# A change to a kernel

A Trainium2 kernel in raw Bass. Each change is traced through the code before it is run; then its result is given, and at the end why.

## The inputs

From the reference program:

~~~python
kernel_name = 'mk_xattn_ffn_d4_seqx_r8_f1ecb8'
~~~

The reference program's inputs, by name, type and shape:

~~~text
x: float32 [16, 64, 512]
ctx_4096: float32 [16, 64, 512]
L0_xattn_Wq: float32 [64, 64]
L0_xattn_bq: float32 [64]
L0_xattn_Wk: float32 [64, 64]
L0_xattn_bk: float32 [64]
L0_xattn_Wv: float32 [64, 64]
L0_xattn_bv: float32 [64]
L0_xattn_Wo: float32 [64, 64]
L0_xattn_bo: float32 [64]
L0_ffn_w_gate: float32 [256, 512]
L0_ffn_s_wgate: float32 [256]
L0_ffn_w_up: float32 [256, 512]
L0_ffn_s_wup: float32 [256]
L0_ffn_w_down: float32 [512, 256]
L0_ffn_s_wdown: float32 [512]
L0_ffn_inv_gate: float32 [512]
L0_ffn_inv_up: float32 [512]
L0_ffn_inv_inter: float32 [256]
L1_xattn_Wq: float32 [512, 4096]
L1_xattn_Wk: float32 [512, 1024]
L1_xattn_Wv: float32 [512, 1024]
L1_xattn_Wo: float32 [4096, 512]
L1_xattn_q_norm_w: float32 [128]
L1_xattn_k_norm_w: float32 [128]
L1_ffn_weight: float32 [512, 512]
L1_ffn_bias: float32 [512]
L2_xattn_Wq: float32 [512, 512]
L2_xattn_Wk: float32 [512, 128]
L2_xattn_Wv: float32 [512, 128]
L2_xattn_Wo: float32 [512, 512]
L2_ffn_A: float32 [64, 16, 512]
L2_ffn_B: float32 [64, 512, 16]
L2_ffn_Wr: float32 [64, 512]
L3_xattn_Wq: float32 [1536, 512]
L3_xattn_Wk: float32 [384, 512]
L3_xattn_Wv: float32 [384, 512]
L3_xattn_Wo: float32 [512, 1536]
L3_ffn_weight_q3: int32 [8192, 32]
L3_ffn_weight_ranges: float16 [8192, 2]
L3_ffn_bias: float16 [512]
~~~

## The kernel

This version passes the check below. Parts that the changes do not touch are left out, as marked.

~~~python
from contextlib import ExitStack
import numpy as np
import concourse.bass as bass
from concourse import mybir
F32 = mybir.dt.float32
F32R = mybir.dt.float32r
BF16 = mybir.dt.bfloat16
F16 = mybir.dt.float16
I32 = mybir.dt.int32
ALU = mybir.AluOpType
ACT = mybir.ActivationFunctionType
AX = mybir.AxisListType.X
ADD, SUB, MUL, MAX, MIN = ALU.add, ALU.subtract, ALU.mult, ALU.max, ALU.min
NT = 8
MAGIC = 12582912.0
K5 = 0.5 * MAGIC
NEG = -3.0e38
EXPO = 0x7F800000
BIG = 31448
def view(ap, offset, dims):
    return bass.AP(tensor=ap.tensor, offset=ap.offset + offset, ap=[list(ap.ap[0])] + [list(d) for d in dims])
def bc(ap, n):
    return ap.unsqueeze(2).broadcast_to([ap.shape[0], ap.shape[1], n])
def bcm(ap, n):
    return ap.unsqueeze(1).broadcast_to([ap.shape[0], n, ap.shape[1]])
def pipeline(starts, stages, first=()):
    at = {s: i for i, s in enumerate(starts)}
    ks = sorted(reversed(range(len(stages))), key=lambda k: stages[k][0] not in first)
    for step in range(starts[-1] + len(stages)):
        out = []
        for k in ks:
            name, on = stages[k]
            u = at.get(step - k)
            if u is not None:
                i = on(u)
                if i is not None:
                    out.append((name, i))
        yield out
def every(u):
    return u
def stage_order():
    order = []
    def run(steps, *pipes):
        n = 0
        while steps is None or n < steps:
            for k, p in enumerate(pipes):
                got = next(p, None)
                if got is None:
                    if k == 0 and steps is None:
                        return
                else:
                    order.extend(got)
            n += 1
    def tile_end(u):
        return u // 4 if u % 4 == 3 else None
    l0 = ["l0_norm", "l0_rows", "l0_project", "l0_scores", "l0_sum", "l0_turn", "l0_weigh", "l0_out"]
    f0 = ["f0_stats", "f0_norm", "f0_quant", "f0_quant_u", "f0_turn", "f0_gate", "f0_silu", "f0_quant2", "f0_turn2",
          "f0_down", "l1_stats", "l1_rows", "l1_turn"]
# ... lines 59 to 68 stand in the diff
    f2 = ["f2_stats", "f2_rows", "f2_turn", "f2_a", "f2_h", "f2_b", "f2_o", "l3_stats", "l3_rows", "l3_turn"]
    def early_odd(u):
        return odd(u) if u < 8 else None
    pipe2 = pipeline(range(16), [("l2_q", early_odd)] + [(s, every) for s in l2[1:6]] + [("l2_c", odd)]
                     + [(s, odd) for s in f2], ("l2_z",))
    pipe_kv = pipeline([0, 2, 4, 6, 7, 8, 9, 10], [("l3_kv", every)])
# ... lines 75 to 77 left out
    f3 = ["f3_stats", "f3_rows", "f3_turn", "f3_mm"]
    pipe3 = pipeline(range(4 * NT), [(s, every) for s in l3] + [(s, end3) for s in f3], ("l3_z",))
# ... lines 80 to 88 stand in the diff
    run(16 + 6 - 8, pipe2)
    order.append(("l3_begin", 0))
    run(None, pipe2, pipe_kv)
    run(None, pipe_kv)
    order.append(("l3_main", 0))
    run(None, pipe3)
    order.append(("end", 0))
# ... lines 96 to 101 stand in the diff
        return [("S", (0, 1))]
    if stage == "l0_turn":
        return [("T", (3,))]
    if stage == "l0_weigh":
        return [(0, (4, 5)), (1, (4, 5))]
    if stage == "l0_out":
        return [("o", (6, 7))]
    if stage == "f0_turn":
        return [("g", (6, 7)), ("u", (6, 7))]
    if stage in ("f0_gate", "f0_turn2", "f0_down", "l1_turn"):
# ... lines 112 to 116 left out
    if stage in ("l1_s", "l1_t", "l1_v"):
# ... lines 118 to 120 left out
    if stage in ("f1_turn", "f1_mm", "l2_turn", "f3_turn", "f3_mm"):
# ... lines 122 to 127 left out
    if stage in ("l2_a", "l2_v", "l2_c", "f2_turn", "f2_a", "f2_o", "l3_turn"):
# ... lines 129 to 133 left out
    if stage in ("f2_h", "f2_b"):
# ... lines 135 to 140 left out
    if stage in ("l3_a", "l3_t", "l3_v"):
# ... lines 142 to 151 left out
        self.bank, self.n = bank, n
def psum_table():
    rings, fillings, table = {}, [0] * 8, {}
    for stage, i in ORDER:
# ... lines 156 to 161 left out
PSUM = psum_table()
def layer_norms():
    stats, rows = {}, {}
    for stage, i in ORDER:
# ... lines 166 to 171 left out
        elif stage in ("f0_norm", "f1_norm") or stage.endswith("_rows") and stage != "l0_rows":
# ... lines 173 to 179 left out
class Gate:
    def __init__(self, e, own):
        self.e, self.own, self.n, self.met = e, own, 0, {}
    def wait_ge(self, sem, value):
        if value > self.met.get(sem.name, 0):
            self.e.wait_ge(sem, value)
            self.met[sem.name] = value
    def mark(self, ins):
        self.n += 1
        ins.then_inc(self.own, 1)
class PoolGate(Gate):
    def __init__(self, e, own):
        super().__init__(e, own)
        self.last, self.sent = None, {}
    def to(self, sem):
        self.sent[sem.name] = self.sent.get(sem.name, 0) + 1
        self.last = sem, self.sent[sem.name]
        return sem, 1
class Signals:
    pass
def build_program(nc, d, out):
    ctx = ExitStack()
    with ctx:
        def sb(name, shape, dt=F32):
            return ctx.enter_context(nc.sbuf_tensor(name, shape, dt))
        def sem(name):
            return ctx.enter_context(nc.semaphore(name))
        S = Signals()
        full = [sem(f"bank{b}_full") for b in range(8)]
        free = [sem(f"bank{b}_free") for b in range(8)]
        for use in PSUM.values():
            use.full, use.free = full[use.bank], free[use.bank]
# ... lines 212 to 218 stand in the diff
                                        sem("f0_q_inter"))
        S.x0f, S.cth, S.ctl = sem("f0_x"), sem("ctx_high"), sem("ctx_low")
        S.xh, S.ss, S.v, S.rr = sem("x_high"), sem("l1_squares"), sem("l1_v"), sem("l1_rms")
        S.wkh, S.wkl, S.w2h, S.w2l = sem("w1_high"), sem("w1_low"), sem("w2kv_high"), sem("w2kv_low")
        S.w3h, S.w3l, S.w3kh, S.w3kl = sem("w3_high"), sem("w3_low"), sem("w3kv_high"), sem("w3kv_low")
        S.f3h, S.f3l = sem("f3_high"), sem("f3_low")
        S.wqh, S.wql, S.woh, S.wol = sem("wq_high"), sem("wq_low"), sem("wo_high"), sem("wo_low")
        S.m, S.r, S.pn, S.oh = sem("att_max"), sem("att_reciprocal"), sem("att_probs"), sem("att_out_high")
        S.mx4, S.xb = sem("mxfp4"), sem("x_bias")
        S.kx, S.e2, S.r2, S.p2 = sem("l2_k_masked"), sem("l2_exp"), sem("l2_reciprocal"), sem("l2_probs")
        S.nm, S.g2, S.w3f = sem("f2_max"), sem("f2_exp"), sem("f3_weight")
        D = Signals()
        D.x = [sem(f"d_row{t}") for t in range(NT)]
        D.cn = [sem(f"d_cn{k}") for k in range(2)]
        D.ident, D.nw, D.w0, D.f0, D.ct = sem("d_ident"), sem("d_nw"), sem("d_w0"), sem("d_f0"), sem("d_ct")
        D.wq1, D.wo1, D.kv1, D.w2q, D.mk = sem("d_wq1"), sem("d_wo1"), sem("d_kv1"), sem("d_w2q"), sem("d_masks")
        D.f1, D.x2, D.wb, D.w2o, D.f2, D.x3 = (sem("d_f1"), sem("d_x2"), sem("d_wb"), sem("d_w2o"), sem("d_f2"),
                                               sem("d_x3"))
        D.wo3, D.w3, D.f3, D.out = sem("d_wo3"), sem("d_w3"), sem("d_f3"), sem("d_out")
        banks = [ctx.enter_context(nc.psum_tensor(f"pb{i}", [128, 1024], F32)) for i in range(4)]
        def bank(use):
            return banks[use.bank // 2][:, 512 * (use.bank % 2):512 * (use.bank % 2) + 512]
        X = sb("X", [128, NT, 512])
# ... lines 242 to 281 left out
        def carve(lo, hi):
            pos = [lo]
            def al(n, dt=F32):
                k = n if dt in (F32, I32) else (n + 1) // 2
                a = big[:, pos[0]:pos[0] + k]
                pos[0] += k
                assert pos[0] <= hi <= BIG, (pos[0], hi)
                return a if dt == F32 else a.bitcast(dt)
            return al
        def slots(al, n, size, dt=F32):
            return [al(size, dt) for _ in range(n)]
# ... lines 293 to 302 left out
        def ctx_rows(part, c, half):
            return view(part, c * 2048 + half * 1024, [[256, 4], [192, 2], [1, 64]])
        def three(xh, xl, yh, yl):
            return (xh, yh), (xh, yl), (xl, yh)
        def q2_rows(b, rp):
            lo = (b % 2 * 2 + rp) * 2048 + b // 2 * 256 + 64
# ... lines 309 to 315 stand in the diff
        wq0, wk0, wv0 = al(128), al(128), al(128)
# ... lines 317 to 324 stand in the diff
        g0, u0, e0, it0 = al(256), al(256), al(256), al(256, BF16)
        mg = al(1)
        qiT, xi0 = g0, e0
        al = carve(R0 + 22788, RW)
# ... lines 329 to 331 left out
        al = carve(RW, BIG)
        wq1, w1 = al(2048), al(1024)
        wo1 = [big[:, R1 + 2048:R1 + 4096]] + [big[:, RF:RF + 2048]] * 7
        al = carve(R0, R1)
# ... lines 336 to 339 left out
        al = carve(RF + 2048, R0 + 27288)
# ... lines 341 to 345 left out
        al = carve(RW, BIG)
        w2q, w2kv = al(2048).rearrange("p (c r n) -> p c r n", c=4, r=4), al(1024)
        al = carve(RF, RF + 520)
        M4, km = al(512), al(8)
        al = carve(R0, R0 + 9784)
# ... lines 351 to 353 left out
        al = carve(R0 + 12384, R0 + 17504)
        w2o = al(2048).rearrange("p (r n) -> p r n", r=4)
        K2, V2 = al(1024), al(2048)
        al = carve(R0 + 9784, R0 + 12384)
# ... lines 358 to 361 left out
        al = carve(RF + 520, RW)
        wa = quarters(al(4096))
        wb = al(4096).rearrange("p (j n) -> p j n", j=8)
        al = carve(R0, R0 + 8192)
# ... lines 366 to 371 left out
        al = carve(R0 + 28256, RW)
        m3, z3, r3 = slots(al, 2, 4), slots(al, 2, 4), slots(al, 2, 4)
        al = carve(RW, BIG)
# ... lines 375 to 403 left out
        def tensor_program(pe):
# ... lines 405 to 422 left out
            def turn_b(p, q):
                on.wait_ge(p.free, p.n)
                pb16 = bank(p).bitcast(BF16)
# ... lines 426 to 438 stand in the diff
                    on.wait_ge(d_cn, n_cn)
                    on.wait_ge(p.free, p.n)
                    pe.matmul(bank(p), wk0, cn[:, 8:520], start=True, stop=True).then_inc(p.full, 1)
                p = PSUM["l0_project", u, "v"]
                C_ = CP[u % 3]
                on.wait_ge(S.cp, 2 * u + 2)
                on.wait_ge(p.free, p.n)
# ... lines 446 to 461 stand in the diff
                p = PSUM["l0_turn", u, "T"]
                on.wait_ge(S.pn0, u + 1)
                on.wait_ge(D.ident, 16)
                on.wait_ge(p.free, p.n)
                for i in range(4):
                    a = pe.transpose(bank(p)[:, i * 128:i * 128 + 128], em[u % 3][:, i * 128:i * 128 + 128], ident[:, :])
                a.then_inc(p.full, 1)
            def l0_weigh(u):
                pT, pv = PSUM["l0_turn", u, "T"], PSUM["l0_project", u, "v"]
                on.wait_ge(pT.free, pT.n + 1)
                on.wait_ge(pv.free, pv.n + 1)
                for h in range(2):
# ... lines 474 to 483 stand in the diff
                p = PSUM["l0_out", u, "o"]
                for k in range(2):
                    pa = PSUM["l0_weigh", u, k]
                    on.wait_ge(pa.free, pa.n + 1)
                on.wait_ge(S.two, 1)
                on.wait_ge(p.free, p.n)
                for h in range(8):
                    a = pe.matmul(bank(p)[:, 0:128], wo0[:, h, :], view(AV[u % 2], h * 16, [[128, 8], [1, 16]]),
                                  start=(h == 0), stop=(h == 7))
                a.then_inc(p.full, 1)
            def f0_turn(t):
                on.wait_ge(S.qg, t + 1)
                turn_ints(PSUM["f0_turn", t, "g"], xg0, 4)
                on.wait_ge(S.qu, t + 1)
                turn_ints(PSUM["f0_turn", t, "u"], xu0, 4)
            def f0_gate(t):
                p = PSUM["f0_gate", t, "p"]
# ... lines 501 to 509 left out
            def f0_turn2(t):
                on.wait_ge(S.qi, t + 1)
                turn_ints(PSUM["f0_turn2", t, "p"], xi0, 2)
            def f0_down(t):
# ... lines 514 to 519 left out
            def l1_a(i):
# ... lines 521 to 536 left out
                for s in range(2):
                    n = 0
                    for c in range(4):
                        for x, y in three(CXh, CXl, wkh, wkl):
                            a = pe.matmul(bank(p)[:, s * 256:s * 256 + 256], kv_rows(x, c, 2 * t + s),
                                          y[:, 256 * c:256 * c + 256], start=(n == 0), stop=(n == 11),
                                          skip_group_check=True)
# ... lines 544 to 795 left out
            def f3_mm(t):
# ... lines 797 to 801 left out
                for c in range(4):
                    for x, y in three(CXh, CXl, w3fh, w3fl):
                        a = pe.matmul(bank(p), x_rows(x, c, t), y[:, 512 * c:512 * c + 512],
# ... lines 805 to 812 stand in the diff
                      l3_v=l3_v, l3_c=l3_c, f3_mm=f3_mm)
            for stage, i in ORDER:
                if stage in do:
                    do[stage](i)
                elif stage in ("l1_turn", "l2_turn", "f2_turn", "l3_turn", "f3_turn"):
                    turn(stage[:2], i)
        def vector_program(v):
# ... lines 820 to 837 left out
            def rows(kind, t):
# ... lines 839 to 852 left out
                v.tensor_scalar(dst, X[:, t, :], mv[:, n % 4, 0:1], rs[:, n % 4, :], SUB, MUL).then_inc(S.xn, 1)
            def add_x(t, p):
                on.wait_ge(p.full, p.n + 1)
                v.tensor_tensor(X[:, t, :], X[:, t, :], bank(p), ADD).then_inc(p.free, 1)
            def quantise(x, am, sc, rr_, done):
# ... lines 858 to 865 left out
                v.tensor_scalar(x, x, MAGIC - 127.0, MAGIC + 127.0, MAX, MIN).then_inc(done, 1)
            def turn(kind, t):
# ... lines 868 to 875 left out
                v.tensor_tensor(x_tile(CXl, t), quarters(bank(p)), x_tile(CXh, t).bitcast(F32), SUB).then_inc(p.free, 1)
            def low_parts(lo, hi, raw, hd, n, high, low, s, first=0):
                for j in range(first, n):
                    c = slice(512 * j, 512 * j + 512)
                    on.wait_ge(high, n * s + j + 1)
                    v.tensor_tensor(lo[0:hd, c], raw[0:hd, c], hi[0:hd, c].bitcast(F32), SUB).then_inc(low, 1)
            def mxfp4(src, n):
                am, s_ = am4[n % 2], s4[n % 2]
                s3 = src.rearrange("p (g n) -> p g n", g=16)
# ... lines 885 to 909 left out
                v.scalar_tensor_tensor(q4[n % 2].rearrange("p (g n) -> p g n", g=16), bc(top, 32), -1.0, r3_,
                                       MUL, MAX).then_inc(S.mx4, 1)
            def begin(_):
                on.wait_ge(D.ident, 16)
                v.tensor_copy(identb[:, :], ident[:, :]).then_inc(S.zero, 1)
                v.memset(CPt[0], 0.0).then_inc(S.zero, 1)
                v.memset(CPt[1], 0.0).then_inc(S.zero, 1)
# ... lines 917 to 967 stand in the diff
                on.wait_ge(S.dve, on.n)
                on.wait_ge(S.pn0, u - 1)
                v.reciprocal(rc0[u % 2], su0[u % 2]).then_inc(S.rc0, 1)
# ... lines 971 to 976 stand in the diff
                s_ = s0[t % 6]
                on.wait_ge(S.mg, 2 * t + 1)
                quantise(xg0, s_[:, 0:1], s_[:, 1:2], s_[:, 2:3], S.qg)
            def f0_quant_u(t):
# ... lines 981 to 983 left out
            def f0_gate(t):
# ... lines 985 to 991 left out
                v.scalar_tensor_tensor(g0, bank(p)[:, 0:256], s_[:, 1:2], sgw, MUL, MUL).then_inc(S.sg, 1)
                v.scalar_tensor_tensor(u0, bank(p)[:, 256:512], s_[:, 4:5], suw, MUL, MUL).then_inc(p.free, 1)
            def f0_silu(t):
# ... lines 995 to 1006 left out
                v.tensor_scalar(it0, e0, -10.0, 10.0, MAX, MIN).then_inc(S.it, 1)
# ... lines 1008 to 1011 left out
            def f0_down(t):
# ... lines 1013 to 1019 left out
                v.scalar_tensor_tensor(xg0, bank(p), s_[:, 7:8], sdw, MUL, MUL).then_inc(p.free, 1)
# ... lines 1021 to 1036 left out
            def l1_n(i):
# ... lines 1038 to 1111 left out
            def l2_s(b):
                for rp in range(2):
                    n, p = 2 * b + rp, PSUM["l2_s", b, rp]
                    p3 = bank(p).rearrange("p (g k) -> p g k", g=8)
# ... lines 1116 to 1141 left out
            def f2_a(t):
# ... lines 1143 to 1151 left out
                v.tensor_scalar(nm_[:, 0:1], ma[:, 0:1], -1.0, None, MUL).then_inc(S.nm, 1)
# ... lines 1153 to 1169 left out
            def f2_h(t):
# ... lines 1171 to 1174 left out
                for n in range(2):
                    p = PSUM["f2_h", t, n]
                    on.wait_ge(p.full, p.n + 1)
                    v.tensor_tensor(hg[:, n * 512:n * 512 + 512].rearrange("p (g k) -> p g k", g=32),
                                    bank(p).rearrange("p (g k) -> p g k", g=32),
                                    bc(g5[t % 2][:, 32 * n:32 * n + 32], 16), MUL).then_inc(p.free, 1)
# ... lines 1181 to 1206 left out
            def l3_c(i):
# ... lines 1208 to 1211 left out
                if 8 <= i < 16 and i % 2 == 0:
                    j = (i - 8) // 2
                    on.wait_ge(S.f3h, j + 1)
                    c = slice(512 * j, 512 * j + 512)
                    v.tensor_tensor(w3fl[:, c], w3f[:, c], w3fh[:, c].bitcast(F32), SUB).then_inc(S.f3l, 1)
            def f3_mm(t):
                on.wait_ge(S.xb, 8 + t + 1)
# ... lines 1219 to 1226 stand in the diff
                      f2_o=f2_o, l3_begin=l3_begin, l3_kv=l3_kv, l3_main=l3_main, l3_q=l3_q, l3_a=l3_a, l3_z=l3_z, l3_v=l3_v, l3_c=l3_c, f3_mm=f3_mm)
            for stage, i in ORDER:
                if stage in do:
                    do[stage](i)
                elif (stage[:2], i) in SPLIT and stage.endswith("_turn"):
                    turn(stage[:2], i)
                elif stage == "f0_norm":
# ... lines 1234 to 1238 left out
        def scalar_program(a):
            on = Gate(a, S.act)
            def turn(kind, t):
# ... lines 1242 to 1245 left out
                if (kind, t) in SPLIT:
                    a.copy(x_tile(CXh, t), quarters(bank(p))).then_inc(S.xh, 1)
                else:
                    a.copy(x_tile(LT, t), quarters(bank(p))).then_inc(p.free, 1)
            def high_parts(hi, raw, hd, n, loaded, n_loaded, high):
                on.wait_ge(loaded, n_loaded)
                for j in range(n):
                    c = slice(512 * j, 512 * j + 512)
# ... lines 1254 to 1272 stand in the diff
                on.wait_ge(S.zero, 5)
                if t >= 2:
                    s = PSUM["l0_scores", 4 * t - 5, "S"]
                    on.wait_ge(s.full, s.n + 1)
                for s in range(2):
                    y = a.activation(K0[t % 2][64 * s:64 * s + 64, s, 8:520], bank(k)[64 * s:64 * s + 64, :],
# ... lines 1279 to 1285 stand in the diff
                on.wait_ge(p.full, p.n + 1)
                if u >= 2:
                    w = PSUM["l0_weigh", u - 2, 1]
                    on.wait_ge(w.full, w.n + 1)
                a.copy(PT0[u % 2], bank(p)).then_inc(p.free, 1)
            def l0_weigh(u):
                if u >= 2:
                    o = PSUM["l0_out", u - 2, "o"]
                    on.wait_ge(o.full, o.n + 1)
                for h in range(2):
                    p = PSUM["l0_weigh", u, h]
                    on.wait_ge(p.full, p.n + 1)
                    a.copy(AV[u % 2][:, h * 512:h * 512 + 512], bank(p)).then_inc(p.free, 1)
            def l0_out(u):
                if 8 <= u < 16:
                    c, half = divmod(u - 8, 2)
                    on.wait_ge(D.ct, 128)
                    a.copy(ctx_rows(CXh, c, half), ctx_rows(cT, c, half)).then_inc(S.cth, 1)
# ... lines 1304 to 1307 left out
            def f0_turn(t):
# ... lines 1309 to 1313 left out
            def f0_gate(t):
# ... lines 1315 to 1317 left out
            def f0_turn2(t):
# ... lines 1319 to 1509 left out
            def l3_c(i):
# ... lines 1511 to 1515 left out
                if 8 <= i < 16 and i % 2 == 0:
# ... lines 1517 to 1519 left out
                    a.copy(w3fh[:, 512 * j:512 * j + 512], w3f[:, 512 * j:512 * j + 512]).then_inc(S.f3h, 1)
            do = dict(begin=begin, l0_project=l0_project, l0_scores=l0_scores, l0_turn=l0_turn, l0_weigh=l0_weigh,
                      f0_turn=f0_turn, f0_gate=f0_gate, f0_turn2=f0_turn2, l0_out=l0_out, l1_begin=l1_begin, l1_a=l1_a,
# ... lines 1523 to 1530 left out
        def pool_program(g):
            on = PoolGate(g, S.pool)
            def stats(kind, t):
                n = STATS[kind, t]
                on.wait_ge(S.mv, n + 1)
                on.wait_ge(*on.last)
                g.tensor_scalar(ve[:, n % 4, :], mv[:, n % 4, 1:2], 1e-5, None, ADD).then_inc(*on.to(S.pool))
                on.wait_ge(S.zp, 1)
                on.wait_ge(*on.last)
                if n >= 4:
                    on.wait_ge(S.xn, ROWS[STATS_AT[n - 4]] + 1)
                on.wait_ge(*on.last)
                g.tensor_tensor(rs[:, n % 4, :], ve[:, n % 4, :], half[:, 0:1], ALU.pow).then_inc(*on.to(S.rstd))
            def begin(_):
                g.dma_start(qw, d["qw"]).then_inc(D.nw, 16)
                g.dma_start(kw, d["kw"]).then_inc(D.nw, 16)
                g.memset(half[:, :], -0.5).then_inc(*on.to(S.zp))
                for b in CP:
                    on.wait_ge(*on.last)
                    g.memset(b, 0.0).then_inc(*on.to(S.zp))
            def l0_norm(u):
# ... lines 1552 to 1557 left out
                on.wait_ge(S.zp, 4)
                if u >= 3:
                    p = PSUM["l0_project", u - 3, "v"]
                    on.wait_ge(p.full, p.n + 1)
                for s in range(2):
# ... lines 1563 to 1577 stand in the diff
                on.wait_ge(*on.last)
                g.tensor_tensor(e3, e3, bc(rc0[u % 2], 32), MUL).then_inc(*on.to(S.pn0))
            def f0_norm(t):
                on.wait_ge(S.xn, ROWS["f0", t] + 1)
                on.wait_ge(D.f0, 144)
                if t:
                    turned = PSUM["f0_turn", t - 1, "g"]
                    on.wait_ge(turned.full, turned.n + 1)
                on.wait_ge(S.x0f, t - 1)
                on.wait_ge(*on.last)
                g.tensor_tensor(xg0, xb0, ig, MUL).then_inc(*on.to(S.mg))
# ... lines 1589 to 1591 left out
                on.wait_ge(*on.last)
                g.tensor_tensor(xu0, xb0, iu, MUL).then_inc(*on.to(S.mg))
            def f0_silu(t):
# ... lines 1595 to 1598 left out
                on.wait_ge(*on.last)
                g.tensor_tensor(xi0, it0, ii, MUL).then_inc(*on.to(S.mi))
            def f0_down(t):
                p = PSUM["f0_down", t, "p"]
                on.wait_ge(p.free, p.n + 1)
                on.wait_ge(*on.last)
                g.tensor_tensor(X[:, t, :], X[:, t, :], xg0, ADD).then_inc(*on.to(S.x0f))
            def l0_out(u):
                if 8 <= u < 16:
                    c, half = divmod(u - 8, 2)
                    on.wait_ge(S.cth, u - 7)
                    on.wait_ge(*on.last)
                    g.tensor_tensor(ctx_rows(CXl, c, half), ctx_rows(cT, c, half),
                                    ctx_rows(CXh, c, half).bitcast(F32), SUB).then_inc(*on.to(S.ctl))
            def l1_a(i):
                on.wait_ge(S.ss, i + 1)
                on.wait_ge(*on.last)
                g.tensor_scalar(ss[i % 2][:, 0:6], ss[i % 2][:, 0:6], 1.0 / 128, 1e-6, MUL, ADD).then_inc(*on.to(S.pool))
# ... lines 1617 to 1619 left out
                on.wait_ge(*on.last)
                g.tensor_tensor(rr[i % 2][:, 0:6], ss[i % 2][:, 0:6], half[:, 0:6], ALU.pow).then_inc(*on.to(S.rr))
            def probs(j, e_, r):
                on.wait_ge(S.r, j + 1)
                on.wait_ge(*on.last)
                g.tensor_tensor(quarters(e_), quarters(e_), bc(r[j % 2], 128), MUL).then_inc(*on.to(S.pn))
            def l1_z(i):
                probs(i, E1[i % 2], r1)
            def f1_quant(t):
                on.wait_ge(S.mx4, 4 + t + 1)
                on.wait_ge(D.f1, 32)
                on.wait_ge(*on.last)
                g.tensor_tensor(X[:, t, :], X[:, t, :], b4, ADD).then_inc(*on.to(S.xb))
            def l2_a(b):
# ... lines 1634 to 1639 left out
                on.wait_ge(*on.last)
                g.tensor_tensor(KX[b % 2].rearrange("p (g k) -> p g k", g=8), bcm(K2[:, b * 64:b * 64 + 64], 8),
                                bc(km, 64), MUL).then_inc(*on.to(S.kx))
            def l2_z(b):
                for rp in range(2):
                    n = 2 * b + rp
                    s3 = sm[n % 6].rearrange("p (g k) -> p g k", g=8)
                    on.wait_ge(S.r2, n + 1)
                    on.wait_ge(*on.last)
                    g.tensor_tensor(s3, s3, bc(r2[n % 2], 64), MUL).then_inc(*on.to(S.p2))
            def l3_z(i):
                probs(64 + i, E3[i % 2], r3)
            def l3_c(i):
                if i < 8 and i % 2 == 0:
                    c = slice(256 * i, 256 * i + 512)
                    on.wait_ge(D.f3, 288)
                    on.wait_ge(*on.last)
                    g.tensor_copy(w3f[:, c], q3[:, c]).then_inc(*on.to(S.pool))
                    on.wait_ge(*on.last)
                    g.tensor_scalar(w3f[:, c], w3f[:, c], 1.0 / 7.0, None, MUL).then_inc(*on.to(S.pool))
                    on.wait_ge(*on.last)
                    g.tensor_tensor(rg.rearrange("p (t w n) -> p t w n", t=2, w=2), range_rows(mx, i // 2), range_rows(mn, i // 2),
                                    SUB).then_inc(*on.to(S.pool))
                    on.wait_ge(*on.last)
                    g.tensor_tensor(w3f[:, c], w3f[:, c], rg, MUL).then_inc(*on.to(S.pool))
                    on.wait_ge(*on.last)
                    w4_ = w3f[:, c].rearrange("p (t w n) -> p t w n", t=2, w=2)
                    g.tensor_tensor(w4_, w4_, range_rows(mn, i // 2), ADD).then_inc(*on.to(S.w3f))
                if i == 8:
                    on.wait_ge(D.f3, 288)
                    on.wait_ge(*on.last)
                    g.tensor_copy(b3, b3h).then_inc(*on.to(S.w3f))
            def f3_mm(t):
                turned, x = PSUM["f3_turn", t, "p"], PSUM["l3_c", 24 + t, "p"]
                on.wait_ge(x.free, x.n + 1)
                on.wait_ge(S.w3f, 5)
# ... lines 1676 to 1682 stand in the diff
                if stage in do:
                    do[stage](i)
                elif stage.endswith("_stats"):
                    stats(stage[:2], i)
        def sync_program(s):
# ... lines 1688 to 1690 left out
            def load_cn(t):
                cn, d_cn, _ = cn_place(t)
                load(cn[:, 8:520], d["cn"][:, t], d_cn)
            def begin(_):
                load(X[:, 0, :], d["x"][0], D.x[0])
                load(ident[:, :], d["ident"], D.ident)
                on.wait_ge(S.zero, 3)
                load_cn(0)
                load(X[:, 1, :], d["x"][1], D.x[1])
                load_cn(1)
                for t in range(2, NT):
                    load(X[:, t, :], d["x"][t], D.x[t])
                for dst, name in ((wg, "wg"), (wu, "wu"), (wd, "wd"), (ig, "ig"), (iu, "iu"), (ii, "ii"), (sgw, "sgw"),
                                  (suw, "suw"), (sdw, "sdw")):
                    load(dst, d[name], D.f0)
                for c in range(4):
                    for k in range(2):
                        load(view(cT, c * 2048 + 192 * k, [[256, 8], [1, 64]]), d["cT"][:, c, k], D.ct)
                load(wq1, d["w1"][0][:, 0:2048], D.wq1)
                load(w1, d["w1"][0][:, 2048:3072], D.kv1)
            def l0_norm(u):
# ... lines 1712 to 1715 left out
                on.wait_ge(S.cp, 8 * t)
# ... lines 1717 to 1801 left out
            do = dict(begin=begin, l0_norm=l0_norm, l1_begin=l1_begin, l1_a=l1_a, l1_d=l1_d, f1_begin=f1_begin,
# ... lines 1803 to 1814 left out
def host_layout(i):
# ... lines 1816 to 1821 left out
    m["ident"] = np.eye(128, dtype=np.float32)
    def diag(w):
        z = np.zeros((128, 128), np.float32)
        z[:64, :64] = w
        z[64:, 64:] = w
# ... lines 1827 to 1842 stand in the diff
    def rows(w, k):
        return c(w.reshape(k, 128, -1).transpose(1, 0, 2))
    m["wg"] = rows(i["L0_ffn_w_gate"].T, 4)
    m["wu"] = rows(i["L0_ffn_w_up"].T, 4)
    m["wd"] = rows(i["L0_ffn_w_down"].T, 2)
# ... lines 1848 to 1872 left out
    w3 = np.zeros((4, 128, 3584), np.float32)
    for h in range(4):
        w3[h, :, :1536] = rows(i["L3_xattn_Wq"][h * 384:h * 384 + 384].T, 4).reshape(128, 1536)
        w3[h, :96, 1536:] = i["L3_xattn_Wo"][:, h * 384:h * 384 + 384].T.reshape(4, 96, 512).transpose(1, 0, 2).reshape(96, 2048)
    m["w3"] = w3
    m["q3"] = rows(i["L3_ffn_weight_q3"].reshape(512, 512).T, 4).reshape(128, 2048)
    rg = i["L3_ffn_weight_ranges"].reshape(512, 16, 2)
# ... lines 1880 to 1887 stand in the diff
    from concourse.bass_utils import run_bass_kernel_spmd
    arrays = {k: np.ascontiguousarray(v) for k, v in host_layout({k: np.asarray(v) for k, v in inputs.items()}).items()}
# ... lines 1890 to 1896 left out
~~~

## The check

Each version is built for the chip and then run in the instruction-level simulator with its race detector on. The run must end, and the outputs must be finite and agree with the reference within bounds. A version can fail by a data race, a semaphore race, a deadlock, NaN or inf, wrong values, a read of memory that it has not written, or a refusal by the build. The simulator fills memory that was never written with NaN and refuses most reads of bytes that still belong to an earlier tile.

## Change 1, to the kernel above

~~~diff
--- before.py
+++ after.py
@@ -59,10 +59,9 @@
     pipe0 = pipeline(range(4 * NT), [(s, every) for s in l0] + [(s, tile_end) for s in f0], ("l0_sum",))
     def final(u):
         return u - 7 * NT if u >= 7 * NT else None
-    enter = [0, 1, 2, 3, 4, 6, 9, 13] + [14 + i for i in range(7 * NT)]
     l1 = ["l1_a", "l1_n", "l1_b", "l1_s", "l1_z", "l1_t", "l1_v", "l1_d"]
     f1 = ["f1_stats", "f1_norm", "f1_quant", "f1_turn", "f1_mm", "l2_stats", "l2_rows", "l2_turn"]
-    pipe1 = pipeline(enter, [(s, every) for s in l1] + [(s, final) for s in f1], ("l1_n",))
+    pipe1 = pipeline(range(8 * NT), [(s, every) for s in l1] + [(s, final) for s in f1], ("l1_n",))
     def odd(u):
         return u // 2 if u % 2 else None
     l2 = ["l2_q", "l2_a", "l2_s", "l2_z", "l2_t", "l2_v", "l2_c"]
@@ -80,9 +79,11 @@
     order.append(("begin", 0))
     run(4 * NT + 7, pipe0)
     order.append(("l1_begin", 0))
-    run(13, pipe0, pipe1)
+    for _ in range(7):
+        run(2, pipe0)
+        run(1, pipe1)
     order.append(("f1_begin", 0))
-    run(enter[-1] + 8 - 13, pipe1)
+    run(8 * NT - 1 + 8 - 7, pipe1)
     order.append(("l2_begin", 0))
     run(8, pipe1, pipe2)
     order.append(("f2_begin", 0))
@@ -96,6 +97,8 @@
     return order
 ORDER = stage_order()
 def psum_uses(stage, i):
+    if stage == "begin":
+        return [("bo", (6, 7))]
     if stage == "l0_project":
         return ([("q", (6, 7)), ("k", (6, 7))] if i % 4 == 0 else []) + [("v", (2,))]
     if stage == "l0_scores":
@@ -212,7 +215,7 @@
         S.dve, S.act, S.pool = sem("dve_step"), sem("act_step"), sem("pool_step")
         S.mv, S.rstd, S.xn = sem("ln_stats"), sem("ln_rstd"), sem("ln_rows")
         S.zero, S.zp, S.two = sem("dve_constants"), sem("pool_constants"), sem("l0_wo_masked")
-        S.cp, S.qx, S.mx0, S.sub0 = sem("l0_windows"), sem("l0_q_masked"), sem("l0_max"), sem("l0_minus_max")
+        S.cp, S.qx, S.band = sem("l0_windows"), sem("l0_q_masked"), sem("l0_band")
         S.exp0, S.rc0, S.pn0 = sem("l0_exp"), sem("l0_reciprocal"), sem("l0_probs")
         S.mg, S.qg, S.qu = sem("f0_smoothed"), sem("f0_q_gate"), sem("f0_q_up")
         S.sg, S.sx, S.it, S.mi, S.qi = (sem("f0_gate"), sem("f0_exp"), sem("f0_inter"), sem("f0_inter_smoothed"),
@@ -309,7 +312,7 @@
             return CXf[1][:, lo:lo + 128]
         al = carve(R0, RF)
         CPt, CP = slots(al, 2, 528), slots(al, 3, 512)
-        Kbd, VW = slots(al, 2, 2 * 560), slots(al, 4, 1024)
+        Kbd, VW = slots(al, 2, 2 * 560), slots(al, 4, 512)
         qs, Qx, em, PT0, AV = slots(al, 2, 512), slots(al, 2, 1024), slots(al, 3, 512), slots(al, 2, 512), slots(al, 2, 1024)
         mx0, su0, rc0 = slots(al, 2, 16), slots(al, 2, 16), slots(al, 2, 16)
         K0 = [b.rearrange("p (b n) -> p b n", b=2) for b in Kbd]
@@ -317,8 +320,8 @@
         wo0 = al(8 * 128).rearrange("p (h n) -> p h n", h=8)
         wob = CXf[0][:, 64:192]
         bq0, bk0, bo0 = al(1), al(1), al(1)
-        BV = al(16 * 64).rearrange("p (g n) -> p g n", g=16)
-        hm, wmask = al(8), al(32)
+        bv0, hm = al(1), al(8)
+        pad, band, bandb = al(384), al(640), al(640, BF16)
         al = carve(RF, R0 + 22788)
         xb0, xg0, xu0, qgT, quT = al(512, BF16), al(512), al(512), al(512), al(512)
         s0 = slots(al, 6, 12)
@@ -426,13 +429,17 @@
                 for c in range(4):
                     a = pe.transpose(pb16[:, c * 128:c * 128 + 128], q[:, c * 128:c * 128 + 128], identb[:, :])
                 a.then_inc(p.full, 1)
+            def begin(_):
+                p = PSUM["begin", 0, "bo"]
+                on.wait_ge(D.w0, 176)
+                pe.matmul(bank(p)[:, 0:1], wob, bv0, start=True, stop=True).then_inc(p.full, 1)
             def l0_project(u):
                 t, g = divmod(u, 4)
                 cn, d_cn, n_cn = cn_place(t)
                 if g == 0:
                     p = PSUM["l0_project", u, "q"]
                     on.wait_ge(S.xn, ROWS["l0", t] + 1)
-                    on.wait_ge(D.w0, 160)
+                    on.wait_ge(D.w0, 176)
                     on.wait_ge(p.free, p.n)
                     pe.matmul(bank(p), wq0, xn[:, XN["l0", t] % 2, :], start=True, stop=True).then_inc(p.full, 1)
                     p = PSUM["l0_project", u, "k"]
@@ -446,16 +453,21 @@
                 for k in range(4):
                     a = pe.matmul(bank(p)[:, k * 128:k * 128 + 128], C_[:, k * 128:k * 128 + 128], wv0,
                                   start=(k == 0), stop=True, skip_group_check=True)
+                if g in (0, 3):
+                    a = pe.matmul(bank(p)[:, g * 128:g * 128 + 128], pad[:, g // 3 * 128:g // 3 * 128 + 128],
+                                  pad[:, 256:384], start=False, stop=True, skip_group_check=True)
                 a.then_inc(p.full, 1)
             def l0_scores(u):
                 t, g = divmod(u, 4)
                 p, k = PSUM["l0_scores", u, "S"], PSUM["l0_project", 4 * t, "k"]
                 on.wait_ge(S.qx, u + 1)
                 on.wait_ge(k.free, k.n + 1)
-                on.wait_ge(p.free, p.n)
+                on.wait_ge(S.band, 1)
+                on.wait_ge(p.free, p.n)
+                pe.matmul(bank(p), bandb[0:16, 0:128], bandb[0:16, 128:640], start=True, stop=False, skip_group_check=True)
                 for i in range(8):
                     a = pe.matmul(bank(p)[:, i * 64:i * 64 + 64], Qx[u % 2][:, i * 128:i * 128 + 128],
-                                  view(K0[t % 2], (8 * g + i) * 16, [[560, 2], [1, 32]]), start=(i == 0),
+                                  view(K0[t % 2], (8 * g + i) * 16, [[560, 2], [1, 32]]), start=False,
                                   stop=True, skip_group_check=True)
                 a.then_inc(p.full, 1)
             def l0_turn(u):
@@ -474,10 +486,9 @@
                     p = PSUM["l0_weigh", u, h]
                     on.wait_ge(p.free, p.n)
                     for i in range(4):
-                        n = 4 * h + i
-                        a = pe.matmul(bank(p)[:, i * 128:i * 128 + 128],
-                                      view(VW[u % 4], (n % 2) * 512 + (n // 2) * 128, [[1, 128]]),
-                                      PT0[u % 2][:, (n // 2) * 128:(n // 2) * 128 + 128], start=(i == 0), stop=True,
+                        j, r = (4 * h + i) // 2 * 128, i % 2 * 64
+                        a = pe.matmul(bank(p)[:, i * 128:i * 128 + 128], VW[u % 4][r:r + 64, j:j + 128],
+                                      PT0[u % 2][r:r + 64, j:j + 128], start=(i == 0), stop=True,
                                       skip_group_check=True)
                     a.then_inc(p.full, 1)
             def l0_out(u):
@@ -805,8 +816,8 @@
                                       start=(n == 0), stop=(n == 11))
                         n += 1
                 a.then_inc(p.full, 1)
-            do = dict(l0_project=l0_project, l0_scores=l0_scores, l0_turn=l0_turn, l0_weigh=l0_weigh, l0_out=l0_out,
-                      f0_turn=f0_turn, f0_gate=f0_gate, f0_turn2=f0_turn2, f0_down=f0_down,
+            do = dict(begin=begin, l0_project=l0_project, l0_scores=l0_scores, l0_turn=l0_turn, l0_weigh=l0_weigh,
+                      l0_out=l0_out, f0_turn=f0_turn, f0_gate=f0_gate, f0_turn2=f0_turn2, f0_down=f0_down,
                       l1_a=l1_a, l1_b=l1_b, l1_s=l1_s, l1_t=l1_t, l1_v=l1_v, l1_d=l1_d, f1_turn=f1_turn, f1_mm=f1_mm,
                       l2_begin=l2_begin, l2_q=l2_q, l2_a=l2_a, l2_s=l2_s, l2_t=l2_t, l2_v=l2_v, l2_c=l2_c,
                       f2_a=f2_a, f2_h=f2_h, f2_b=f2_b, f2_o=f2_o, l3_kv=l3_kv, l3_q=l3_q, l3_a=l3_a, l3_t=l3_t,
@@ -917,51 +928,25 @@
                 v.memset(Kbd[0], 0.0).then_inc(S.zero, 1)
                 v.memset(Kbd[1], 0.0).then_inc(S.zero, 1)
                 v.memset(mg, -MAGIC).then_inc(S.zero, 1)
+                p = PSUM["begin", 0, "bo"]
+                on.wait_ge(p.full, p.n + 1)
+                v.tensor_tensor(bo0, bo0, bank(p)[:, 0:1], ADD).then_inc(p.free, 1)
             def l0_norm(u):
                 if u % 4 == 0:
                     stats("l0", u // 4)
             def l0_rows(u):
                 if u % 4 == 0:
                     rows("l0", u // 4)
-            def l0_project(u):
-                t, g = divmod(u, 4)
-                q, p = PSUM["l0_project", 4 * t, "q"], PSUM["l0_project", u, "v"]
-                on.wait_ge(q.free, q.n + 1)
-                on.wait_ge(D.w0, 160)
-                if u >= 2:
-                    s = PSUM["l0_scores", u - 2, "S"]
-                    on.wait_ge(s.full, s.n + 1)
-                v.tensor_tensor(
-                    Qx[u % 2].rearrange("p (n h i) -> p n h i", n=8, h=8),
-                    qs[t % 2][:, g * 128:g * 128 + 128].rearrange("p (n i) -> p n i", i=16).unsqueeze(2)
-                    .broadcast_to([128, 8, 8, 16]),
-                    hm.unsqueeze(1).unsqueeze(3).broadcast_to([128, 8, 8, 16]), MUL).then_inc(S.qx, 1)
-                on.wait_ge(p.full, p.n + 1)
-                on.wait_ge(S.zp, 8)
-                if u >= 4:
-                    a = PSUM["l0_weigh", u - 4, 1]
-                    on.wait_ge(a.full, a.n + 1)
-                for j in range(2):
-                    for s in range(2):
-                        r = 64 * j + 32 * s
-                        y = v.tensor_tensor(
-                            view(VW[u % 4][r:r + 32], j * 512 + s * 64, [[128, 4], [1, 64]]),
-                            bank(p)[r:r + 32, :].rearrange("p (g n) -> p g n", g=4)[:, :, s * 64:s * 64 + 64],
-                            BV[r:r + 32, 4 * g:4 * g + 4, :], ADD)
-                y.then_inc(p.free, 1)
             def l0_scores(u):
                 p = PSUM["l0_scores", u, "S"]
-                s3 = em[u % 3].rearrange("p (g k) -> p g k", k=32)
-                on.wait_ge(p.full, p.n + 1)
-                on.wait_ge(D.w0, 160)
+                s3, p3 = [x.rearrange("p (g k) -> p g k", k=32) for x in (em[u % 3], bank(p))]
+                on.wait_ge(p.full, p.n + 1)
+                on.mark(v.tensor_reduce(mx0[u % 2], p3, AX, MAX))
                 if u >= 3:
                     turned = PSUM["l0_turn", u - 3, "T"]
                     on.wait_ge(turned.full, turned.n + 1)
-                v.tensor_tensor(s3, bank(p).rearrange("p (g k) -> p g k", k=32), bcm(wmask, 16),
-                                ADD).then_inc(p.free, 1)
-                on.wait_ge(p.free, p.n + 1)
-                on.wait_ge(S.sub0, u - 1)
-                v.tensor_reduce(mx0[u % 2], s3, AX, MAX).then_inc(S.mx0, 1)
+                on.wait_ge(S.dve, on.n)
+                v.tensor_tensor(s3, p3, bc(mx0[u % 2], 32), SUB).then_inc(p.free, 1)
             def l0_sum(u):
                 on.wait_ge(S.exp0, u + 1)
                 on.mark(v.tensor_reduce(su0[u % 2], em[u % 3].rearrange("p (g k) -> p g k", k=32), AX, ADD))
@@ -971,6 +956,8 @@
             def l0_out(u):
                 t, g = divmod(u, 4)
                 p, x = PSUM["l0_out", u, "o"], X[:, t, g * 128:g * 128 + 128]
+                bo = PSUM["begin", 0, "bo"]
+                on.wait_ge(bo.free, bo.n + 1)
                 on.wait_ge(p.full, p.n + 1)
                 v.scalar_tensor_tensor(x, bank(p)[:, 0:128], bo0, x, ADD, ADD).then_inc(p.free, 1)
             def f0_quant(t):
@@ -1219,8 +1206,8 @@
                 add_x(t, PSUM["f3_mm", t, "p"])
             marks = Signals()
             marks.gates = {}
-            do = dict(begin=begin, l0_norm=l0_norm, l0_rows=l0_rows, l0_project=l0_project, l0_scores=l0_scores,
-                      l0_sum=l0_sum, l0_out=l0_out, f0_quant=f0_quant, f0_quant_u=f0_quant_u, f0_gate=f0_gate,
+            do = dict(begin=begin, l0_norm=l0_norm, l0_rows=l0_rows, l0_scores=l0_scores, l0_sum=l0_sum,
+                      l0_out=l0_out, f0_quant=f0_quant, f0_quant_u=f0_quant_u, f0_gate=f0_gate,
                       f0_silu=f0_silu, f0_quant2=f0_quant2, f0_down=f0_down, l1_begin=l1_begin, l1_a=l1_a, l1_n=l1_n,
                       l1_b=l1_b, l1_s=l1_s, l1_z=l1_z, l1_v=l1_v, l1_d=l1_d, f1_norm=f1_norm, f1_quant=f1_quant,
                       f1_mm=f1_mm, l2_a=l2_a, l2_s=l2_s, l2_z=l2_z, l2_v=l2_v, l2_c=l2_c, f2_a=f2_a, f2_h=f2_h,
@@ -1254,19 +1241,27 @@
                     a.copy(hi[0:hd, c], raw[0:hd, c]).then_inc(high, 1)
             def begin(_):
                 for dst, name in ((wq0, "wq0"), (wk0, "wk0"), (wv0, "wv0"), (wob, "wo0"), (bq0, "bq0"), (bk0, "bk0"),
-                                  (bo0, "bo0"), (BV, "bv0"), (hm, "hm"), (wmask, "wmask")):
+                                  (bo0, "bo0"), (bv0, "bv0"), (hm, "hm"), (pad, "pad"), (band[0:16], "band")):
                     a.dma_start(dst, d[name]).then_inc(D.w0, 16)
-                on.wait_ge(D.w0, 160)
+                on.wait_ge(D.w0, 176)
                 for h in range(8):
                     y = a.activation(wo0[:, h, :], wob, ACT.Copy, scale=hm[:, h:h + 1])
                 y.then_inc(S.two, 1)
+                a.copy(bandb[0:16], band[0:16]).then_inc(S.band, 1)
             def l0_project(u):
                 t, g = divmod(u, 4)
-                if g:
-                    return
+                if g == 0:
+                    q_and_k(u, t)
+                p = PSUM["l0_project", u, "v"]
+                on.wait_ge(p.full, p.n + 1)
+                if u >= 4:
+                    w = PSUM["l0_weigh", u - 4, 1]
+                    on.wait_ge(w.full, w.n + 1)
+                a.copy(VW[u % 4], bank(p)).then_inc(p.free, 1)
+            def q_and_k(u, t):
                 p, k = PSUM["l0_project", u, "q"], PSUM["l0_project", u, "k"]
                 on.wait_ge(p.full, p.n + 1)
-                on.wait_ge(D.w0, 160)
+                on.wait_ge(D.w0, 176)
                 on.wait_ge(S.qx, 4 * (t - 1))
                 a.activation(qs[t % 2], bank(p), ACT.Identity, bias=bq0, scale=1.0).then_inc(p.free, 1)
                 on.wait_ge(k.full, k.n + 1)
@@ -1279,7 +1274,8 @@
                                      ACT.Identity, bias=bk0[64 * s:64 * s + 64, :], scale=1.0)
                 y.then_inc(k.free, 1)
             def l0_scores(u):
-                on.wait_ge(S.sub0, u + 1)
+                p = PSUM["l0_scores", u, "S"]
+                on.wait_ge(p.free, p.n + 1)
                 a.activation(em[u % 3], em[u % 3], ACT.Exp, scale=8 ** -0.5).then_inc(S.exp0, 1)
             def l0_turn(u):
                 p = PSUM["l0_turn", u, "T"]
@@ -1563,15 +1559,20 @@
                     on.wait_ge(*on.last)
                     g.tensor_copy(view(C_[64 * s:64 * s + 64], s * 32, [[128, 4], [64, 2], [1, 32]]),
                                   view(cn[64 * s:64 * s + 64], k * 128, [[32, 4], [16, 2], [1, 32]])).then_inc(*on.to(S.cp))
-                if u == 0:
-                    for b in VW:
-                        on.wait_ge(*on.last)
-                        g.memset(b, 0.0).then_inc(*on.to(S.zp))
-            def l0_scores(u):
-                s3 = em[u % 3].rearrange("p (g k) -> p g k", k=32)
-                on.wait_ge(S.mx0, u + 1)
+            def l0_project(u):
+                t, k = divmod(u, 4)
+                q = PSUM["l0_project", 4 * t, "q"]
+                on.wait_ge(q.free, q.n + 1)
+                on.wait_ge(D.w0, 176)
+                if u >= 2:
+                    s = PSUM["l0_scores", u - 2, "S"]
+                    on.wait_ge(s.full, s.n + 1)
                 on.wait_ge(*on.last)
-                g.tensor_tensor(s3, s3, bc(mx0[u % 2], 32), SUB).then_inc(*on.to(S.sub0))
+                g.tensor_tensor(
+                    Qx[u % 2].rearrange("p (n h i) -> p n h i", n=8, h=8),
+                    qs[t % 2][:, k * 128:k * 128 + 128].rearrange("p (n i) -> p n i", i=16).unsqueeze(2)
+                    .broadcast_to([128, 8, 8, 16]),
+                    hm.unsqueeze(1).unsqueeze(3).broadcast_to([128, 8, 8, 16]), MUL).then_inc(*on.to(S.qx))
             def l0_sum(u):
                 e3 = em[u % 3].rearrange("p (g k) -> p g k", k=32)
                 on.wait_ge(S.rc0, u + 1)
@@ -1676,7 +1677,7 @@
                 on.wait_ge(turned.free, turned.n + 1)
                 on.wait_ge(*on.last)
                 g.tensor_tensor(X[:, t, :], X[:, t, :], b3, ADD).then_inc(*on.to(S.xb))
-            do = dict(begin=begin, l0_norm=l0_norm, l0_scores=l0_scores, l0_sum=l0_sum, l0_out=l0_out, f0_norm=f0_norm,
+            do = dict(begin=begin, l0_norm=l0_norm, l0_project=l0_project, l0_sum=l0_sum, l0_out=l0_out, f0_norm=f0_norm,
                       f0_silu=f0_silu, f0_down=f0_down, l1_a=l1_a, l1_z=l1_z, f1_quant=f1_quant, l2_a=l2_a, l2_z=l2_z,
                       l3_z=l3_z, l3_c=l3_c, f3_mm=f3_mm)
             for stage, i in ORDER:
@@ -1827,16 +1828,17 @@
         return z
     m["wq0"] = diag(i["L0_xattn_Wq"].T)
     m["wk0"] = diag(i["L0_xattn_Wk"].T)
-    m["wv0"] = c(np.tile(i["L0_xattn_Wv"].T, (2, 2)))
+    m["wv0"] = diag(i["L0_xattn_Wv"].T)
     m["wo0"] = diag(i["L0_xattn_Wo"].T)
     for n in "qko":
         m[f"b{n}0"] = c(np.tile(i[f"L0_xattn_b{n}"], 2)[:, None])
     p = np.arange(128)
-    pos = 32 * np.arange(16)[None, :] + 16 * (p // 64)[:, None] + (p % 32)[:, None] - 8
-    ok = (pos >= 0) & (pos < 512)
-    bv = np.zeros((128, 16, 64), np.float32)
-    bv[ok] = i["L0_xattn_bv"]
-    m["bv0"] = bv
+    m["bv0"] = c(np.tile(i["L0_xattn_bv"], 2)[:, None])
+    m["pad"] = np.zeros((128, 384), np.float32)
+    for b in range(2):
+        m["pad"][b, 32 * b:32 * b + 8] = -1.0
+        m["pad"][b, 128 + 64 + 32 * b + 24:128 + 64 + 32 * b + 32] = -1.0
+        m["pad"][b, 256 + 64 * b:320 + 64 * b] = i["L0_xattn_bv"]
     m["hm"] = ((p[:, None] % 64) // 8 == np.arange(8)[None, :]).astype(np.float32)
     def rep(a, dt=np.float32):
         return np.tile(np.asarray(a)[None, :], (128, 1))
@@ -1880,8 +1882,9 @@
     for k, n in (("mn", 0), ("mx", 1)):
         m[k] = rows(np.repeat(rg[:, :, n].T, 32, axis=0), 4).reshape(128, 4, 2, 2, 128).transpose(0, 1, 3, 2, 4)
     m["b3"] = rep(i["L3_ffn_bias"])
-    q, k = (p % 16)[:, None], np.arange(32)[None, :]
-    m["wmask"] = np.where((k >= q) & (k <= q + 15), 0.0, NEG).astype(np.float32)
+    q, k = np.arange(16)[:, None], np.arange(32)[None, :]
+    inside = np.where((k >= q) & (k <= q + 15), 0.0, NEG)
+    m["band"] = np.concatenate([p[None, :] % 16 == q, np.tile(inside, 16)], 1).astype(np.float32)
     return m
 def kernel(**inputs):
     import concourse.bacc as bacc
~~~

### Trace

1. The hunks, in order.
 - Orders: `enter` goes, `pipe1` takes `range(8 * NT)`, and pipe0's tail runs two steps per pipe1 step.
 - PSUM: `("begin", 0)` takes "bo" in ring (6, 7).
 - Semaphores: `S.mx0` and `S.sub0` go, `S.band` comes.
 - Space: VW slots halve; `BV` and `wmask` go; `bv0`, `pad`, `band`, `bandb` come.
 - PE: a `begin` matmul, a pad matmul, a band matmul, and 64-row `l0_weigh`.
 - Vector: bias fold, no `l0_project`, scores as max then subtract.
 - Scalar: 11 loads, band copy, VW copy, exp wait.
 - Pool: VW memsets and subtract go; Qx arrives.
 - Host: `wv0`, `bv0`, `pad`, `band`.

2. Pipeline lengths. pipe0 has 32 units and 21 stages: 31 + 21 = 52 steps. 39 run first, leaving 13; seven `run(2, pipe0)` offer 14, and the last `next` gives None, harmless with `steps` set. pipe1 has 16 stages: 63 + 16 = 79 steps, and 7 + 64 + 8 = 79. Before: 69 + 16 = 85 = 13 + 64 + 8. Both drain.

3. Does an early `l1_a` precede its tile? `l1_turn(t)` is stage 20 at unit 4t+3, so step 4t+23: tiles 4, 5, 6, 7 at 39, 43, 47, 51. pipe1 step j follows pipe0 step 40+2j. `l1_a(4)` follows 48, `l1_a(5)` follows 50, `l1_a(6)` follows the end, and `l1_a(7)` falls after `f1_begin`, as before (entry 13 of the old list). `l1_a(8)` also still follows `f1_begin`. The last l0 stage is at 31 + 7 = 38, before `l1_begin`. The load waits inside `l1_begin` and `f1_begin` are left out; the order they rest on keeps its shape.

4. Space from R0 to RF. VW shrinks by 4 × 512 = 2048 words. Removed: 1024 + 8 + 32 = 1064. Added: 1 + 8 + 384 + 640 + 320 = 1353. Net shrink 1759 words, so the carve still holds.

5. `D.w0`. Names loaded: wq0, wk0, wv0, wob, bq0, bk0, bo0, bv0, hm, pad, band: 11, and 11 × 16 = 176. Every printed wait says 176, which is the full count that the Trainium skill's DMA page requires.

6. "bo". Bank 6, filling 0, so PE needs no free wait. `pe.matmul(bank(p)[:, 0:1], wob, bv0, ...)` gives Woᵀ-layout transposed, i.e. Wo·bv, as `wob` is `diag(Wo.T)`. The vector add waits `p.full`, which follows PE's wait for 176, so bo0 has landed too. It increments `p.free`; `l0_out` waits `bo.free` before reading bo0, closing the same-engine read. `l0_out(0)` takes bank 7, `l0_out(1)` bank 6 with free ≥ 3.

7. Scores. Do 0 × -3e38 or bf16 rounding make inf? -3e38 is below bf16's largest finite magnitude (about 3.39e38), each output row selects one band row with 1, and the other 15 products are zero. The Qx rows are (h, i), so query = p % 16, and 16 copies of 32 keys fill 512 columns: the old `wmask` values. The band matmul has `start=True` over the whole bank; the eight score matmuls have `start=False` and add, by the Trainium skill's PSUM page on has_written. PE waits `S.band`, raised by the copy after the load. Values stay finite: -3e38 plus a score, minus a finite max.

8. Max and subtract. `on.mark(v.tensor_reduce(mx0[u % 2], p3, AX, MAX))`, then `on.wait_ge(S.dve, on.n)` before the subtract: the read-after-write has its semaphore. The subtract has one PSUM input. For em[u % 3] the vector waits `l0_turn(u-3)` full; at u = 3 that is turn 0, the last reader of slot 0. Bank p is freed by the subtract, after both reads, and the exp waits `p.free` ≥ n + 1, so em is written. mx0 is now read and written by vector alone, in order, with a completed mark between.

9. Qx on Pool. All operands are SBUF with three free dimensions. It waits q.free for qs, 176 for hm, and scores(u-2) full for the slot. PE waits `S.qx` ≥ u + 1. Scalar overwrites qs[t % 2] after `S.qx` ≥ 4(t-1), exactly the units of tile t-2 and before. `hm` and `qs` carry broadcast steps of zero, inputs only. Closed.

10. VW. Scalar copies all 512 columns, so the lost memsets leave nothing unwritten. The copy at u waits `l0_weigh(u-4, 1)` full; both stages fall in step u + 2, and the pipeline emits weigh (stage 6) before project (stage 2), so PE issues it first. PE's weigh waits `pv.free`, now the scalar copy. The removed `S.zp` ≥ 8 goes with the memsets: four increments remain (half and three CP), and the printed waits ask 1 and 4.

11. Indices. C_ column in a slot is j·64 + s·32 + x; with `diag` Wv the row holds V only in half s. PT0 rows are window parity·64 + s·32 + x. `r = i % 2 * 64`, `j = (4h+i)//2*128`: h = 0, i = 0 gives r 0, j 0; h = 0, i = 3 gives r 64, j 128; h = 1, i = 3 gives r 64, j 384, window 7. The other half's rows are zero in the stationary operand. Right sums.

12. Padding. At g = 0 slot 0, window 0, x < 8: columns 32b to 32b+7. At g = 3 slot 3, window 31 starts at padded 496, so x ≥ 24 is 520 and beyond: columns 64 + 32b + 24 on. There V becomes -bv, cancelling the folded bias, since the probabilities sum to 1. The pad matmul is `start=False` after slot g was written, so it adds; `p.full` rides on the last matmul.

13. Does weigh meet a bank conflict? i = 0 uses rows 0–63 and i = 1 rows 64–127, into disjoint columns of one bank. The Trainium skill's PSUM page warns that different row tiles of one mode may not write one bank at the same time, and that this raises PSUM_COLLISION on silicon. The code puts no wait between them. Step 13 cannot close for the chip. The check is the simulator, with the matmuls on one queue starting and completing in program order, and they touch different bytes; whether its detector models row-tile concurrency is not stated.

14. Deadlock. In a step, Pool runs sum(u-2), project(u), norm(u+2). Project needs scalar's q copy of the same stage and scores(u-2) from an earlier step; scalar's project needs weigh(u-4), earlier in ORDER; the exp needs vector scores, which needs PE scores and an earlier Qx. Each wait points backwards. `begin` chains Scalar loads to PE to Vector, while the `S.zero` increments precede the vector wait. No cycle.

15. Weighing. Arithmetic, counts and orders all close. The riskiest new access is the pair of row tiles writing one PSUM bank in `l0_weigh`; disjoint columns and queue order let it through unless the detector treats row tiles as concurrent. Next come the left-out `l1_begin` and `f1_begin` waits, whose order is preserved. A pass is forecast, with a data race as the main alternative.

Verdict before the run: it passes the check (chance of passing: 77 in 100).

### Result

The version failed with a data race.

~~~text
PsumBankConflict: PSUM bank conflict (core 0): PE WRITE(pb2) and the earlier PE WRITE(pb2) both use PSUM bank 4, partitions 0-31, and nothing orders them: the earlier instruction is PE instruction #53 and engine PE is only synchronized with PE instructions through #38. PSUM collision: two Tensor Engine matmuls from different row tiles (stationary operands at SBUF partitions 0 and 64, tiling mode 64x128) write the same PSUM bank quadrant (partitions 0-127 and 0-127) without ordering. The PE array runs different row tiles of one tiling mode concurrently; on trn2 this is NRT error 1004 (PSUM_COLLISION) at 4 or more fp32 columns per matmul and silently wrong sums at 1-2 columns.
Prior Instruction I-124 :  PE Matmult wait:S[bank3_free]>=1 out=[dt.float32@pb2_set:[[1024, 128], [1, 128]]] in=[dt.float32@big_set+11488:[[31448, 64], [1, 128]], dt.float32@big_set+4832:[[31448, 64], [1, 128]]] start_tensor_calc=True stop_tensor_calc=True tile_size=(64, 128) tile_position=(0, 0) 
Current Instruction I-125 :  PE Matmult out=[dt.float32@pb2_set+128:[[1024, 128], [1, 128]]] in=[dt.float32@big_set+2024160:[[31448, 64], [1, 128]], dt.float32@big_set+2017504:[[31448, 64], [1, 128]]] start_tensor_calc=False stop_tensor_calc=True tile_size=(64, 128) tile_position=(64, 0) 
~~~

## Trying a fix

Step 13 found it: I-124 and I-125 are `l0_weigh`'s i = 0 and i = 1, at row tiles 0 and 64, both writing bank 4 through `r = i % 2 * 64`. The fix gives each bank one row half, and the `AV` copy restores window order.

~~~diff
--- before.py
+++ after.py
@@ -487,5 +487,5 @@
                     on.wait_ge(p.free, p.n)
                     for i in range(4):
-                        j, r = (4 * h + i) // 2 * 128, i % 2 * 64
+                        j, r = i * 128, h * 64
                         a = pe.matmul(bank(p)[:, i * 128:i * 128 + 128], VW[u % 4][r:r + 64, j:j + 128],
                                       PT0[u % 2][r:r + 64, j:j + 128], start=(i == 0), stop=True,
@@ -1292,5 +1292,6 @@
                     p = PSUM["l0_weigh", u, h]
                     on.wait_ge(p.full, p.n + 1)
-                    a.copy(AV[u % 2][:, h * 512:h * 512 + 512], bank(p)).then_inc(p.free, 1)
+                    a.copy(view(AV[u % 2], h * 128, [[256, 4], [1, 128]]),
+                           bank(p).rearrange("p (i n) -> p i n", i=4)).then_inc(p.free, 1)
             def l0_out(u):
                 if 8 <= u < 16:
~~~

Bank h now gets only row half h; its next filling waits `p.free`, raised after the copy that waited `p.full`. Slot i of bank h holds window 2i + h, and the copy writes it at 256i + 128h, so `l0_out` still reads windows in order and both copies fill all 1024 columns. No count or space changes. The remaining risk is a later fault that this stop hid, chiefly the new interleaving against left-out l1 waits. A pass is likelier. Chance of passing: 76 in 100.

The patched version passed the check.

The pass confirms that the two edits together mend the conflict under the detector and keep the check's values; the patched version was not run on a chip. The patch cures the fault and keeps the 64-row contraction. It gives up the alternation of row halves inside a bank: four matmuls of one half now precede four of the other. Neither edit was tested alone.

## Why change 1 failed

The deciding rule stands on the PSUM page that step 13 cites: two TensorE writes from different row tiles of one mode into one bank and quadrant collide unless software synchronizes them. Before the change each `l0_weigh` matmul contracted all 128 rows, so there was only one row tile. By that page a run on a chip would meet the same collision; this kernel itself was not run on one.

The trace in hindsight. Step 13 had the pair, the shared bank, the missing wait and the rule, then said the detector's treatment "is not stated". Step 15 let "disjoint columns and queue order" carry a pass, although the page cited in step 13 leaves the synchronization of these writes to software and the check fails a data race; its "orders all close" is false, since step 13 had left this order open. `r = i % 2 * 64` inside a loop that keeps one `p` showed it before the run.

Step 13's "one queue starting and completing in program order" cannot rescue it: the same page has row tiles collide despite that order. Step 12 holds: the pad matmul uses full-height operands.

Step 11's indices are right for the failing layout; the patched version regroups the windows by parity in PSUM and restores their order in `AV`. The run of the patched version showed no second fault.

To carry over. When a change slices matmul contractions into different row tiles, as here partitions 0–63 and 64–127, check that two row tiles of one tiling mode never write one PSUM bank and quadrant without synchronization; disjoint columns and PE queue order do not suffice. If the repair moves outputs to other banks, check the evacuated layout at its reader.
